# A change to a kernel

A Trainium2 kernel in raw Bass. Each change is traced through the code before it is run; then its result is given, and at the end why.

## The inputs

From the reference program:

~~~python
kernel_name = 'mk_prb_d1_jaxref_r8_7f3f34'
~~~

The reference program's inputs, by name, type and shape:

~~~text
L0_attn_X: float32 [8, 512, 128]
L0_attn_W_q: float32 [128, 128]
L0_attn_W_k: float32 [32, 128]
L0_attn_W_v: float32 [32, 128]
L0_attn_W_o: float32 [128, 128]
L0_ffn_centroids: float32 [8, 128]
L0_ffn_gamma: float32 [8, 128]
L0_ffn_beta: float32 [8, 128]
L0_ffn_W1: float32 [8, 512, 128]
L0_ffn_b1: float32 [8, 512]
L0_ffn_W2: float32 [8, 128, 512]
L0_ffn_b2: float32 [8, 128]
~~~

## The kernel

This version passes the check below. Parts that the changes do not touch are left out, as marked.

~~~python
from contextlib import ExitStack
import numpy as np
import concourse.bass as bass
from concourse import mybir
F32 = mybir.dt.float32
BF16 = mybir.dt.bfloat16
I32 = mybir.dt.int32
ALU = mybir.AluOpType
ACT = mybir.ActivationFunctionType
AX = mybir.AxisListType.X
P = 128
NB = 8
NI = 4
NK = NB * NI
S = 512
D = 128
NH = 16
NG = 4
NS = NB * NG
E = 8
# ... lines 21 to 23 left out
NT = (NK * P + E * (P - 1)) // P
ROW = 1168
# ... lines 26 to 29 left out
XW = D + 4
C_TOK, C_RS = D, D + 1
NY = NK * P + NT * P
# ... lines 33 to 47 left out
SCO = [512, 0, 1536, 1024, 2560, 2048, 3584, 3072, 4608, 4096]
NU = 10
CUTS = [(4, 0), (8, 1), (8, 3), (10, 2)]
CUT = [0, 1, 3, 2]
LAST = 2
W = 5
SO, PO, OO, HO = 12, 17, 20, 21
VO = [0, 1, 2, 1]
ROUTE = 16
STATS = {3: 1, 4: 2, 5: 4, 6: 5, 7: 6}
NORM = {1: 3, 2: 4, 3: 7, 4: 8, 5: 10, 6: 11, 7: 12}
# ... lines 59 to 67 stand in the diff
def prob(h, j):
    o = 4096 + 512 * (h % 2) + 256 * (h // 2) if j == 2 else (2048 if j else 0) + 512 * h + (384 if j == 3 else 0)
    return o, S - j * P
def add(table, s, item):
    table.setdefault(s, []).append(item)
def plan():
    t = {k: {} for k in ("stats var inv norm fill rope xnT rsc xrT K Q V ops resid route weights scatter load xn in up dn out mx split sc mT "
# ... lines 75 to 98 stand in the diff
        add(t["var"], s, i)
    for i, s in ((2, 1), (3, 5), (4, 9), (5, 12)):
        add(t["inv"], s, i)
    for b in range(1, NB):
        add(t["norm"], NORM[b], b)
        add(t["rope"], ROPE[b], b)
        add(t["xnT"], NORM[b] + 2, b)
        add(t["rsc"], NORM[b] + 3, b)
        for kind, after in (("xrT", 4), ("K", 5), ("V", 5), ("Q", 6)):
            add(t[kind], ROPE[b] + after, b)
    for n in range(NG, NS):
        for par in range(2):
            add(t["ops"], W * n - 8 + par + (3 if n == NG else 0), (n, par))
    for i in range(12):
        add(t["route"], ROUTE + i // 3, i)
    for i in range(4):
        add(t["weights"], ROUTE + 5, i)
    for i in range(3):
        add(t["load"], TILES - 3, i)
    for k in range(NK):
        add(t["scatter"], SCAT + k * 5 // 6, k)
    for b in range(NB):
        add(t["resid"], 4 * W * b + 26, b)
    cost = {"mx": 0.23, "sc": 0.08, "xnT": 0.6, "rsc": 1.0, "xrT": 0.6, "K": 0.4, "Q": 0.5, "V": 1.0, "mT": 0.2, "wo": 1.0}
    for s in range(TILES):
        load = sum(c * len(t[kind].get(s, [])) for kind, c in cost.items())
        load += sum((1.0, 0.8, 0.55, 0.3)[j] for n, j in t["pv"].get(s, []))
        for i in range(int(max(0, 1.8 - load) / 0.22)):
            add(t["fill"], s, i)
    tiles(t)
    return t
def misc_uses(t, first, last):
    uses = []
    def use(kind, s, after, items):
        uses.extend((kind, i, s, s + after) for i in items)
    for s in range(first, last):
        for b in t["wo"].get(s, []):
            use("wo", s, 1 if b < NB - 1 else LAST_S, [b])
        use("mT", s, 0, t["mT"].get(s, []))
        use("xT", s, 0, t["in"].get(s, []))
        use("rsc", s, 0, t["rsc"].get(s, []))
        use("xnT", s, 0, t["xnT"].get(s, []))
        use("rt", s, 2, [0 for i in t["route"].get(s, []) if i == 3])
# ... lines 142 to 157 stand in the diff
            return None
        got[kind, i] = (m, held[m][1])
        held[m] = (out, (kind, i))
    return got
def tiles(t):
    cost = {"up": 4, "dn": 4, "in": 1, "wo": 4, "Ot": 2, "aT": 2}
    def load(s):
        return (sum(c * len(t[kind].get(s, [])) for kind, c in cost.items())
                + sum((4, 3, 2, 1)[j] for n, j in t["pv"].get(s, [])))
    def place(kind, item, s):
        while True:
            add(t[kind], s, item)
            if load(s) <= 8 and assign(misc_uses(t, s - 6, s + 6), False):
                return s
            t[kind][s].pop()
            s += 1
    pace = (END - TILES) / NT
    turn, up, dn = TILES - 1, TILES - 2, TILES - 2
    out = [TILES - 9] * 4
    for i in range(NT + 1):
        if i < NT:
            turn = place("in", i, max(turn + 1, TILES + int(pace * i), out[i] + 5))
            add(t["xn"], turn - 2, i)
        if i > 0:
            dn = place("dn", i - 1, up + 3)
            add(t["out"], dn + 2, i - 1)
            out.append(dn + 2)
        if i < NT:
            up = place("up", i, max(turn + 1, up + 2))
PLAN = plan()
FIRST = [(kind, 0, -1, -1) for kind in ("xrT", "K", "Q", "V", "xnT", "rsc")]
PLACE = assign(FIRST + misc_uses(PLAN, 0, LAST_S), True)
LENT = [use for use, (m, before) in PLACE.items() if m == 3][-1]
def at(kind, section):
    return PLAN[kind].get(section, [])
def build(nc, X_d, wq_d, wkv_d, wo_d, cen_d, w0_d, tab_d, cst_d, pad_d, blank_d, out_d):
    with ExitStack() as ctx:
        def sb(name, shape, dt=F32):
            return ctx.enter_context(nc.sbuf_tensor(name, shape, dt))
        def ps(name, shape, dt=F32):
            return ctx.enter_context(nc.psum_tensor(name, shape, dt))
        def dram(name, shape, dt=F32):
            return nc.dram_tensor(name, shape, dt, kind="Internal").ap()
        def sem(name):
            return ctx.enter_context(nc.semaphore(name))
        xs_d = dram("xs_d", (NT * P, XW))
        ys_d = dram("ys_d", (NY, D))
        od = [dram(f"od{b}", (NG, P, S)) for b in range(NB)]
        rd = [dram(f"rd{b}", (P, 64)) for b in range(NB)]
        qd = [dram(f"qd{b}", (2, 3, 64, S), BF16) for b in range(NB)]
        kd = [dram(f"kd{b}", (3, 32, S), BF16) for b in range(NB)]
# ... lines 209 to 217 left out
        wo = sb("wo", [P, P])
# ... lines 219 to 222 left out
        X = sb("X", [P, NK, D])
        xh = sb("xh", [P, NK, XW])
        xr = sb("xr", [P, NK, D])
# ... lines 226 to 234 left out
        V = sb("V", [P, NK, NG, 32])
        PT = [sb(f"PT{i}", [P, NU * 512]) for i in range(2)]
        st1 = sb("st1", [P, NK, 6])
        mv1 = sb("mv1", [P, NK, 2])
        rs1, nb1, vr1 = (sb(n, [P, NK]) for n in ("rs1", "nb1", "vr1"))
        mx = sb("mx", [P, 2, 2, 2, NI])
        nm = sb("nm", [P, 2, 2, 2, 2, NI], BF16)
        mT = sb("mT", [32, 2, P], BF16)
        O = sb("O", [P, 2, S])
        den = sb("den", [P, S])
        rc = sb("rc", [P, 64])
        att = sb("att", [P, NI, D])
        rden = sb("rden", [P, NI, 4])
        attT = sb("attT", [P, 2, S])
        wt = [sb(f"wt{i}", [P, ROW])[:, :] for i in range(4)]
        xt = [sb(f"xt{i}", [P, XW])[:, :] for i in range(3)]
        tid = sb("tid", [P, 4], I32)
        hT = sb("hT", [P, 2, P])
        h1 = sb("h1", [P, 2, 4, P])
        yt = sb("yt", [P, 2, D])
        sc = sb("sc", [P, NK, E])
        smx, sam, alpha, ea = (sb(n, [P, NK]) for n in ("smx", "sam", "alpha", "ea"))
        eq, oh, tot, incl = (sb(n, [P, NK, E]) for n in ("eq", "oh", "tot", "incl"))
        ohb = sb("ohb", [P, NK, E], BF16)
        cmpn = sb("cmpn", [P, E, 32])
        ntl, tend, tst = (sb(n, [P, E]) for n in ("ntl", "tend", "tst"))
        cmpt = sb("cmpt", [P, NT, E])
        et = sb("et", [P, NT])
        posf = sb("posf", [P, NK])
        posi = sb("posi", [P, NK], I32)
        widx = sb("widx", [P, NT], I32)
        MX = [ps(f"MX{i}", [P, 512]) for i in range(3)]
        SC = [ps(f"SC{i}", [P, 512]) for i in range(2)]
        MI = [ps(f"MI{i}", [P, 512]) for i in range(3)]
        l_x = [sem(f"l_x{b}") for b in range(NB)]
        l_c, l_t, l_w, l_w0, zx = sem("l_c"), sem("l_t"), sem("l_w"), sem("l_w0"), sem("zx")
        l_pad0 = sem("l_padk")
        v_warm, p_f, a_t, v_r, a_u, v_o = (sem(n) for n in ("v_warm", "p_f", "a_t", "v_r", "a_u", "v_o"))
        g_clr, ld_q0, ld_first = sem("g_clr"), sem("ld_q0"), sem("ld_first")
        l_pad = [sem(f"l_pad{u}") for u in range(2)]
        ld_op = [sem(f"ld_op{u}") for u in range(2)]
        ld_m = [sem(f"ld_m{q}") for q in range(2)]
        ld_att = [sem(f"ld_att{u}") for u in range(2)]
        ld_rc, ld_den, st_rd, st_k, st_q = sem("ld_rc"), sem("ld_den"), sem("st_rd"), sem("st_k"), sem("st_q")
        st_o = [sem(f"st_o{q}") for q in range(2)]
        ld_wt = [sem(f"ld_wt{i}") for i in range(4)]
        ld_xt = [sem(f"ld_xt{i}") for i in range(3)]
        st_y = [sem(f"st_y{i}") for i in range(2)]
        st_x, st_out = sem("st_x"), sem("st_out")
        ld_yg = [sem(f"ld_yg{b}") for b in range(NB)]
        p_xrT, p_K, p_Q, p_V, p_xnT, p_rsc = (sem(n) for n in ("p_xrT", "p_K", "p_Q", "p_V", "p_xnT", "p_rsc"))
        p_mx, p_sc, p_mT, p_pv, p_wo = (sem(n) for n in ("p_mx", "p_sc", "p_mT", "p_pv", "p_wo"))
        p_Ot, p_aT, p_rt, p_xT, p_up, p_dn = (sem(n) for n in ("p_Ot", "p_aT", "p_rt", "p_xT", "p_up", "p_dn"))
        v_bn, v_ag, v_var, v_rcp, v_rs, v_n0 = (sem(n) for n in ("v_bn", "v_ag", "v_var", "v_rcp", "v_rs", "v_n0"))
        v_rope, v_v2, v_rs2 = (sem(n) for n in ("v_rope", "v_v2", "v_rs2"))
        v_kr, v_k2, v_qr, v_q2, v_V, v_sc = (sem(n) for n in ("v_kr", "v_k2", "v_qr", "v_q2", "v_V", "v_sc"))
        v_mx, v_nm, v_rc, v_attn, v_acc, v_rden, v_att = (sem(n) for n in (
            "v_mx", "v_nm", "v_rc", "v_attn", "v_acc", "v_rden", "v_att"))
        v_rt, v_smx, v_oh, v_alpha, v_tot, v_rtm, v_pos, v_widx = (sem(n) for n in (
            "v_rt", "v_smx", "v_oh", "v_alpha", "v_tot", "v_rtm", "v_pos", "v_widx"))
        v_hT, v_y, v_fin = (sem(n) for n in ("v_hT", "v_y", "v_fin"))
        a_sqrt, a_con, a_xrT, a_k0, a_k1, a_q0, a_q1 = (sem(n) for n in (
# ... lines 297 to 309 stand in the diff
            if was == "fill":
                return None
            if was in ("aT",):
                return a_aT, 1
            if was in ("Ot",):
                return v_att, j - (NS - NG) + 1
            return {"xrT": a_xrT, "K": v_kr, "Q": v_qr, "V": v_V, "xnT": a_xnT, "rsc": v_sc, "wo": v_acc, "mT": a_mT,
                    "rt": v_rtm, "xT": v_hT, "dn": v_y, "pv": a_O}[was], j + 1
        def normed(b):
            return (v_n0, 4) if b == 0 else (a_n, 4 * b)
        def roped(b):
# ... lines 321 to 334 left out
        def acted(t):
            return 16 * (t // 2 + 1)
        def sync_program(e):
            def load_x(b):
                e.dma_start(X[:, NI * b:NI * b + NI, :], X_d[b].rearrange("(i p) d -> p i d", p=P)).then_inc(l_x[b], 16)
# ... lines 340 to 358 left out
            def operands(n, par):
# ... lines 360 to 371 left out
                for r, a, m in KRUNS:
                    e.dma_start(Kop[o + r:o + r + 8 * m, u, g, :],
                                k[a, :, g, :].unsqueeze(0).to_broadcast([m, 8, S])).then_inc(ld_op[n % 2], 16)
# ... lines 375 to 377 left out
            def heads(n):
                b, g, u = n // NG, n % NG, n // NG % 2
                e.wait_ge(a_O, n + 1)
                e.dma_start(od[b][g], O[:, n % 2, :]).then_inc(st_o[n % 2], 16)
# ... lines 382 to 395 left out
            def load_sums(b):
# ... lines 397 to 399 left out
                src = rd[b].rearrange("(k j) t -> k (j t)", j=8).unsqueeze(1).to_broadcast([NH, 8, S])
                e.dma_start(den[:, :], src).then_inc(ld_den, 16)
            def load_tile(t):
                e.wait_ge(st_x, 16 * NK)
                if t >= 3:
                    e.wait_ge(p_xT, t - 2)
                    e.wait_ge(g_tid, t - 2)
# ... lines 407 to 410 left out
            for t, s in ((wkv, wkv_d), (wq, wq_d), (cen, cen_d), (wo, wo_d)):
                e.dma_start(t[:, :], s).then_inc(l_w, 16)
            for b in range(1, NB):
# ... lines 414 to 426 left out
            for s in range(LATE):
# ... lines 428 to 436 left out
                    store_sums(b)
                for b in at("dload", s):
                    load_sums(b)
                for t in at("in", s - 1):
                    if t + 3 < NT:
                        load_tile(t + 3)
                for t in at("load", s):
                    load_tile(t)
                for n, par in at("ops", s):
                    operands(n, par)
# ... lines 447 to 459 stand in the diff
            e.wait_ge(zx, 16)
        def tensor_program(e):
            def claim(kind, i):
                m = emptied(kind, i)
                if m is not None:
                    e.wait_ge(*m)
                return bank(kind, i)
            def turn_n(b):
                o = claim("xnT", b)
                e.wait_ge(*normed(b))
                for i in range(NI):
                    t = e.transpose(o[:, i * P:i * P + P], xh[:, NI * b + i, 0:D], idf)
# ... lines 472 to 500 left out
            def max_unit(n, j):
                b, g, u, k = n // NG, n % NG, n // NG % 2, NU * n + j
                par, blocks = MXU[j]
                half = slice(64 * par, 64 * par + ROWS)
# ... lines 505 to 511 left out
                if k >= 3:
                    e.wait_ge(v_mx, 16 * ((k - 3) // NU) + MXC[(k - 3) % NU + 1])
                for r, i, o in blocks:
                    w = (i + 1) * P
                    t = e.matmul(MX[k % 3][:, o:o + w], queries(n, half, r, 1, i * P, i * P + P)[:, 0, :],
# ... lines 517 to 526 left out
            def score_unit(n, j):
                b, g, u, q, k = n // NG, n % NG, n // NG % 2, n % 2, NU * n + j
                par, blocks = SCU[j]
                half = slice(64 * par, 64 * par + ROWSM)
# ... lines 531 to 538 left out
                if k == 1:
                    e.wait_ge(*read_out(*LENT))
                for r, m, i, o in blocks:
                    w = S - i * P
                    t = e.matmul(SC[k % 2][:, o:o + m * w].rearrange("p (h s) -> p h s", s=w),
# ... lines 544 to 546 left out
            def value_unit(n, j):
                b, g, q = n // NG, n % NG, n % 2
                e.wait_ge(*probs(n, j))
                if j == 0:
                    if g == 0:
                        e.wait_ge(v_V, b + 1)
                    claim("pv", n)
                for h in range(4):
                    o, w = prob(h, j)
                    t = e.matmul(bank("pv", n)[32 * h:32 * h + 32, j * P:S], V[:, NI * b + j, g, :], PT[q][:, o:o + w],
                                 start=(j == 0), stop=(j == LAST), skip_group_check=True)
                t.then_inc(p_pv, 1)
            def product(b):
                u = b % 2
                o = claim("wo", b)
                if b < NB - 1:
# ... lines 563 to 565 left out
                for i in range(NI):
                    t = e.matmul(o[:, i * P:i * P + P], attT[:, u, i * P:i * P + P], wo[:, :], start=True, stop=True)
                t.then_inc(p_wo, 1)
            def turn_heads(n):
                q = n % 2
                o = claim("Ot", n)
                e.wait_ge(a_O, n + 1)
                for i in range(NI):
                    t = e.transpose(o[:, i * P:i * P + P], O[:, q, i * P:i * P + P], idf)
                t.then_inc(p_Ot, 1)
            def turn_att():
                o = claim("aT", NB - 1)
                e.wait_ge(v_att, NG)
                for i in range(NI):
                    t = e.transpose(o[:, i * P:i * P + P], att[:, i, :], idf)
                t.then_inc(p_aT, 1)
            def counts():
                o = claim("rt", 0)
                flat = ohb[:, :, :].rearrange("p k c -> p (k c)")
                e.wait_ge(v_oh, 1)
                e.matmul(o[:, 0:256], trib[:, :], flat, start=True, stop=True)
                e.matmul(o[:, 256:512], oneb[:, :], flat, start=True, stop=True).then_inc(p_rt, 1)
            def tile_in(t):
                o = claim("xT", t)
                e.wait_ge(g_xt, t + 1)
                e.transpose(o[:, 0:P], xt[t % 3][:, 0:D], idf).then_inc(p_xT, 1)
            def tile_up(t):
                w = wt[t % 4]
                o = claim("up", t)
                e.wait_ge(v_hT, t + 1)
                for c in range(4):
                    m = e.matmul(o[:, c * P:c * P + P], w[:, C_W1 + c * P:C_W1 + c * P + P], hT[:, t % 2, :],
                                 start=True, stop=True)
                m.then_inc(p_up, 1)
            def tile_down(t):
                w = wt[t % 4]
                o = claim("dn", t)
                e.wait_ge(a_h, 4 * t + 4)
                for c in range(4):
                    m = e.matmul(o[:, 0:D], h1[:, t % 2, c, :], w[:, C_W2 + c * P:C_W2 + c * P + P], start=(c == 0),
                                 stop=(c == 3))
                m.then_inc(p_dn, 1)
            def first_operands(x):
                if x == 0:
                    e.wait_ge(l_w0, 16)
                    e.wait_ge(a_xrT, 1)
                e.matmul(MX[x][:, :], w0[:, x * P:x * P + P], xrT[:, :], start=True, stop=True).then_inc(p_f, 1)
            def busy(o, m):
                for i in range(m):
                    e.matmul(o[:, :], warm[:, 0:P], warm[:, :], start=True, stop=True)
            e.wait_ge(v_warm, 1)
            busy(SC[0], 24)
# ... lines 618 to 626 left out
            busy(SC[0], 6)
            project_v(0)
            router(0)
            for s in range(LAST_S):
                if at("fill", s) and s < SO - 2:
                    busy(SC[0], len(at("fill", s)))
                units = at("mx", s)
                scores = at("sc", s)
# ... lines 635 to 639 left out
                for b in at("wo", s):
# ... lines 641 to 662 left out
                for n, j in at("pv", s):
# ... lines 664 to 666 left out
                for n in at("Ot", s):
                    turn_heads(n)
                for b in at("aT", s):
                    turn_att()
                if at("fill", s) and ("fill", s) in PLACE:
                    busy(claim("fill", s), len(at("fill", s)))
        def vector_program(e):
            def stats(b):
                e.wait_ge(l_x[b], 16)
                for k in range(NI * b, NI * b + NI):
                    e.bn_stats(st1[:, k, :], X[:, k, :]).then_inc(v_bn, 1)
# ... lines 678 to 680 left out
            def variance(i):
                if i < 5:
                    b0, b1 = INV[i]
                    ks = slice(NI * b0, NI * b1)
                    e.wait_ge(v_ag, NI * b1)
                    e.tensor_scalar(rs1[:, ks], mv1[:, ks, 1], EPS, None, ALU.add).then_inc(v_var, 1)
                else:
                    e.wait_ge(v_rs, 4)
                    e.tensor_tensor(vr1[:, :], rs1[:, :], rs1[:, :], ALU.mult).then_inc(v_v2, 1)
                    e.wait_ge(v_v2, 1)
                    e.tensor_tensor(vr1[:, :], vr1[:, :], mv1[:, :, 1], ALU.mult).then_inc(v_v2, 1)
                    e.wait_ge(v_v2, 2)
                    e.tensor_scalar(xh[:, :, C_RS], vr1[:, :], EPS, None, ALU.add).then_inc(v_var, 1)
            def invert(i):
                e.wait_ge(a_sqrt, i)
                if i == 5:
                    e.reciprocal(xh[:, :, C_RS], xh[:, :, C_RS]).then_inc(v_rs2, 1)
                    return
                b0, b1 = INV[i]
                ks = slice(NI * b0, NI * b1)
                r = rs1[:, ks]
                e.reciprocal(r, r).then_inc(v_rcp, 1)
                e.wait_ge(v_rcp, i)
                e.scalar_tensor_tensor(out=nb1[:, ks], in0=mv1[:, ks, 0], scalar=-1.0, in1=r, op0=ALU.mult,
                                       op1=ALU.mult).then_inc(v_rs, 1)
            def norm0():
                for k in range(NI):
                    e.tensor_scalar(xh[:, k, 0:D], X[:, k, :], mv1[:, k, 0:1], rs1[:, k:k + 1], ALU.subtract,
                                    ALU.mult).then_inc(v_n0, 1)
            def rope0():
                v = xh[:, 0:NI, 0:D].rearrange("p i (c two) -> p i c two", two=2)
# ... lines 712 to 715 left out
                e.tensor_tensor(lo, xe, cosT, ALU.mult).then_inc(v_rope, 1)
                e.tensor_tensor(rt[:, :, :], xo, sinT, ALU.mult).then_inc(v_rope, 1)
                e.wait_ge(v_rope, 2)
                e.tensor_tensor(lo, lo, rt[:, :, :], ALU.subtract).then_inc(v_rope, 1)
                e.tensor_tensor(hi, xe, sinT, ALU.mult).then_inc(v_rope, 1)
                e.wait_ge(v_rope, 3)
                e.tensor_tensor(rt[:, :, :], xo, cosT, ALU.mult).then_inc(v_rope, 1)
# ... lines 723 to 746 left out
            def take_scores(b):
                e.wait_ge(p_rsc, b + 1)
                e.tensor_copy(sc[:, NI * b:NI * b + NI, :],
                              bank("rsc", b)[:, 0:NI * E].rearrange("p (i c) -> p i c", i=NI)).then_inc(v_sc, 1)
            def first_rest(x):
                m = w0[:, 3 * P + (2 if x else 0):3 * P + (3 if x else 1)]
                e.wait_ge(a_t, x + 1)
                e.scalar_tensor_tensor(out=scratch[:, x, :], in0=halves[:, 0, x, :], scalar=m, in1=MX[x][:, :],
                                       op0=ALU.mult, op1=ALU.add).then_inc(v_r, 1)
            def first_part(x):
                m = w0[:, 3 * P + (3 if x else 1):3 * P + (4 if x else 2)]
                e.wait_ge(a_u, x + 1)
                e.scalar_tensor_tensor(out=KQ0[:, x, :], in0=halves[:, 1, x, :], scalar=m, in1=scratch[:, x, :],
                                       op0=ALU.mult, op1=ALU.add).then_inc(v_o, 1)
            def max_unit(n, j):
# ... lines 762 to 766 left out
                for r, i, c in blocks:
                    w = (i + 1) * P
                    o = MX[k % 3][:, c:c + w]
                    e.tensor_tensor_reduce(o, o, cst[:, K_MASK + S - w:K_MASK + S], 1.0, -3e38, ALU.add, ALU.max,
                                           mx[:, q, par, r, i:i + 1]).then_inc(v_mx, 1)
            def split_max(n):
                q = n % 2
                e.wait_ge(v_mx, 16 * n + 16)
                if n >= 2:
                    e.wait_ge(p_mT, n - 1)
                e.tensor_scalar(nm[:, q, :, 0, :, :], mx[:, q, :, :, :], -1.0, None, ALU.mult).then_inc(v_nm, 1)
                e.wait_ge(v_nm, 2 * n + 1)
                e.scalar_tensor_tensor(out=nm[:, q, :, 1, :, :], in0=mx[:, q, :, :, :], scalar=-1.0,
                                       in1=nm[:, q, :, 0, :, :], op0=ALU.mult, op1=ALU.subtract).then_inc(v_nm, 1)
            def divide(n):
                g, i = n % NG, n - (NS - NG)
                v = bank("Ot", n)[:, :].rearrange("p (i h c) -> p i h c", i=NI, h=4)
                e.wait_ge(p_Ot, i + 1)
                if i >= 1:
                    e.wait_ge(v_att, i)
                e.reciprocal(rden[:, :, :], v[:, :, :, 8]).then_inc(v_rden, 1)
                e.wait_ge(v_rden, i + 1)
                e.tensor_tensor(att[:, :, 32 * g:32 * g + 32].rearrange("p i (h d) -> p i h d", h=4), v[:, :, :, 0:8],
                                rden[:, :, :].unsqueeze(3).to_broadcast([P, NI, 4, 8]), ALU.mult).then_inc(v_att, 1)
            def mix(b):
                u = b % 2
                e.wait_ge(ld_att[u], 16 * (b // 2 + 1))
                e.wait_ge(ld_den, 16 * (b + 1))
                e.tensor_tensor(attT[:, u, :], attT[:, u, :], den[:, :], ALU.mult).then_inc(v_attn, 1)
            def accumulate(b):
# ... lines 797 to 810 stand in the diff
            def take_tile(t):
                w = wt[t % 4]
                e.wait_ge(p_xT, t + 1)
                e.wait_ge(ld_wt[t % 4], 16 * (t // 4 + 1))
                if t >= 2:
                    e.wait_ge(p_up, t - 1)
                e.tensor_scalar(hT[:, t % 2, :], bank("xT", t)[:, 0:P], w[:, C_G:C_G + 1], w[:, C_B:C_B + 1], ALU.mult,
                                ALU.add).then_inc(v_hT, 1)
            def take_y(t):
                w = wt[t % 4]
                e.wait_ge(p_dn, t + 1)
                if t >= 2:
                    e.wait_ge(st_y[t % 2], acted(t - 2))
                e.tensor_tensor(yt[:, t % 2, :], bank("dn", t)[:, 0:D], w[:, C_B2:C_B2 + D], ALU.add).then_inc(v_y, 1)
            bc = lambda a: a.unsqueeze(2).to_broadcast([P, NK, E])
            kc = lambda o, n: cst[:, o:o + n]
            ie = lambda o: kc(o, E).unsqueeze(1).to_broadcast([P, NK, E])
            m = bank("rt", 0)
            ranks = m[:, 0:256].rearrange("p (k c) -> p k c", c=E)
            totals = m[:, 256:512].rearrange("p (k c) -> p k c", c=E)
            def route(i):
                if i == 0:
                    e.wait_ge(v_sc, NB)
                    e.tensor_reduce(smx[:, :], sc[:, :, :], AX, ALU.max).then_inc(v_smx, 1)
                    e.wait_ge(v_smx, 1)
                    e.tensor_tensor(eq[:, :, :], sc[:, :, :], bc(smx[:, :]), ALU.is_equal).then_inc(v_rt, 1)
                elif i == 1:
                    e.wait_ge(v_rt, 1)
                    e.scalar_tensor_tensor(out=eq[:, :, :], in0=eq[:, :, :], scalar=-8.0, in1=ie(K_IE8), op0=ALU.mult,
# ... lines 840 to 847 left out
                elif i == 4:
# ... lines 849 to 851 left out
                    e.reciprocal(alpha[:, :], ea[:, :]).then_inc(v_alpha, 1)
                    e.wait_ge(p_rt, 1)
                    e.tensor_copy(tot[:, :, :], totals).then_inc(v_tot, 1)
                elif i == 5:
                    e.wait_ge(v_tot, 1)
                    for c in range(E):
                        e.tensor_tensor_scan(incl[:, :, c], tot[:, :, c], kc(K_Z, NK), 0.0, ALU.add,
                                             ALU.add).then_inc(v_rt, 1)
                elif i == 6:
                    e.wait_ge(v_rt, 13)
                    e.tensor_tensor(cmpn[:, :, :], incl[:, NK - 1, :].unsqueeze(2).to_broadcast([P, E, 32]),
                                    kc(K_J, 32).unsqueeze(1).to_broadcast([P, E, 32]), ALU.is_gt).then_inc(v_rt, 1)
# ... lines 864 to 871 left out
                elif i == 8:
                    e.wait_ge(v_rt, 18)
                    e.scalar_tensor_tensor(out=incl[:, :, :], in0=tst[:, :].unsqueeze(1).to_broadcast([P, NK, E]),
                                           scalar=float(P), in1=incl[:, :, :], op0=ALU.mult, op1=ALU.add).then_inc(v_rt, 1)
                    e.wait_ge(v_rt, 19)
                    e.tensor_tensor(incl[:, :, :], ranks, incl[:, :, :], ALU.add).then_inc(v_rtm, 1)
                elif i == 9:
                    e.wait_ge(v_rtm, 1)
                    e.tensor_tensor(incl[:, :, :], incl[:, :, :], oh[:, :, :], ALU.mult).then_inc(v_rt, 1)
                    e.wait_ge(v_rt, 20)
                    e.tensor_reduce(posf[:, :], incl[:, :, :], AX, ALU.add).then_inc(v_rt, 1)
                elif i == 10:
                    e.wait_ge(v_rt, 21)
                    e.tensor_copy(posi[:, :], posf[:, :]).then_inc(v_pos, 1)
                    e.tensor_tensor(cmpt[:, :, :], kc(K_T, NT).unsqueeze(2).to_broadcast([P, NT, E]),
                                    tend[:, :].unsqueeze(1).to_broadcast([P, NT, E]), ALU.is_ge).then_inc(v_rt, 1)
                elif i == 11:
# ... lines 889 to 891 left out
                    e.tensor_scalar(et[:, :], et[:, :], float(E - 1), float(P), ALU.min, ALU.mult).then_inc(v_rt, 1)
# ... lines 893 to 895 left out
                    e.tensor_copy(widx[:, :], et[:, :]).then_inc(v_widx, 1)
# ... lines 897 to 919 left out
            for s in range(LAST_S):
# ... lines 921 to 947 left out
                    take_v(b)
                for b in at("wo", s - 1):
                    if b < NB - 1:
                        accumulate(b)
                for n in at("Ot", s - 1):
                    divide(n)
                for i in at("route", s):
                    route(i)
                for b in at("den", s):
                    e.wait_ge(ld_rc, 16 * (b + 1))
# ... lines 958 to 966 stand in the diff
                for k in range(NI * b, NI * b + NI):
                    e.activation(xh[:, k, 0:D], X[:, k, :], ACT.Identity, bias=nb1[:, k:k + 1],
                                 scale=rs1[:, k:k + 1]).then_inc(a_n, 1)
            def take_n(b):
                e.wait_ge(p_xnT, b + 1)
                if b >= 1:
                    e.wait_ge(p_rsc, b)
                e.activation(xnT[:, :], bank("xnT", b)[:, :], ACT.Copy).then_inc(a_xnT, 1)
            def take_r(b):
                e.wait_ge(p_xrT, b + 1)
# ... lines 977 to 999 left out
            def exp_unit(n, j):
# ... lines 1001 to 1004 left out
                e.activation(PT[q][:, SCO[j]:SCO[j] + 512], SC[k % 2][:, :], ACT.Exp, scale=SCALE).then_inc(a_ex, 1)
# ... lines 1006 to 1011 left out
            def max_rows(n):
# ... lines 1013 to 1015 left out
                    e.wait_ge(p_sc, scored(b - 2, g))
                for par in range(2):
                    rows = queries(n, slice(64 * par + ROWS, 64 * par + ROWSM), 0, 2, 0, S)
                    e.dma_start(rows.rearrange("p r (i s) -> p (r i) s", s=P),
                                mT[16 * par:16 * par + 16, q, :]).then_inc(ld_m[q], 16)
            def take_heads(n):
                q = n % 2
                e.wait_ge(p_pv, 4 * n + 4)
                if 2 <= n < NS - NG + 2:
                    e.wait_ge(st_o[q], 16 * (n // 2))
                elif n >= 2:
                    e.wait_ge(p_Ot, n - 2 - (NS - NG) + 1)
                e.activation(O[:, q, :], bank("pv", n)[:, :], ACT.Copy).then_inc(a_O, 1)
            def relu(t):
                w = wt[t % 4]
                e.wait_ge(p_up, t + 1)
                if t >= 2:
                    e.wait_ge(p_dn, t - 1)
                for c in range(4):
                    e.activation(h1[:, t % 2, c, :], bank("up", t)[:, c * P:c * P + P], ACT.Relu,
                                 bias=w[:, C_B1 + c:C_B1 + c + 1]).then_inc(a_h, 1)
            def root(i):
                e.wait_ge(v_var, i)
                if i < 5:
                    ks = slice(NI * INV[i][0], NI * INV[i][1])
                    e.activation(rs1[:, ks], rs1[:, ks], ACT.Sqrt).then_inc(a_sqrt, 1)
                else:
                    e.activation(xh[:, :, C_RS], xh[:, :, C_RS], ACT.Sqrt).then_inc(a_sqrt, 1)
            def first_round(x):
                e.wait_ge(p_f, x + 1)
                e.activation(halves[:, 0, x, :], MX[x][:, :], ACT.Copy).then_inc(a_t, 1)
# ... lines 1047 to 1066 left out
            for o in (0, 64):
                for r, a, m in KRUNS:
                    e.dma_start(ko[o + r:o + r + 8 * m, :],
                                k0[a].unsqueeze(0).to_broadcast([m, 8, 4 * S])).then_inc(ld_first, 16)
# ... lines 1071 to 1074 left out
            for s in range(LAST_S):
# ... lines 1076 to 1079 left out
                for n, j in at("sc", s):
# ... lines 1081 to 1091 left out
                for n in at("O", s):
# ... lines 1093 to 1103 left out
                for b in at("aT", s):
                    e.wait_ge(p_aT, 1)
                    e.wait_ge(p_wo, b - 1)
                    e.activation(attT[:, b % 2, :], bank("aT", b)[:, :], ACT.Copy).then_inc(a_aT, 1)
# ... lines 1108 to 1110 left out
        def gpsimd_program(e):
            def rope(b):
                v = xh[:, NI * b:NI * b + NI, 0:D].rearrange("p i (c two) -> p i c two", two=2)
# ... lines 1114 to 1121 left out
                e.tensor_tensor(lo, xe, cosT, ALU.mult).then_inc(g_rope, 1)
                e.tensor_tensor(rt[:, :, :], xo, sinT, ALU.mult).then_inc(g_rope, 1)
                e.wait_ge(g_rope, c + 2)
                e.tensor_tensor(lo, lo, rt[:, :, :], ALU.subtract).then_inc(g_rope, 1)
                e.tensor_tensor(hi, xe, sinT, ALU.mult).then_inc(g_rope, 1)
                e.wait_ge(g_rope, c + 3)
                e.tensor_tensor(rt[:, :, :], xo, cosT, ALU.mult).then_inc(g_rope, 1)
                e.wait_ge(g_rope, c + 5)
                e.tensor_tensor(hi, hi, rt[:, :, :], ALU.add).then_inc(g_rope, 1)
            def mask(n, units, j):
                o, w = (4096, 256) if j == 2 else (prob(0, j)[0], 512)
                o, w = o // P, w // P
                blk = PT[n % 2].rearrange("p (k s) -> p k s", s=P)[:, o:o + 3 * w + 1:w, :]
                e.wait_ge(a_ex, NU * n + units)
                e.affine_select(out=blk, in_=blk, compare_op=ALU.is_ge, fill=0.0, base=0, pattern=[[0, 4], [1, P]],
                                channel_multiplier=-1).then_inc(g_mask, 1)
            def weights(t):
                if t == 0:
                    e.wait_ge(v_widx, 1)
                e.indirect_dma_start(out=wt[t % 4], out_offset=None, in_=tab_d, in_offset=bass.IndirectOffsetOnAxis(
                    ap=widx[:, t:t + 1], axis=0)).then_inc(ld_wt[t % 4], 16)
            def scatter(k):
                if k == 0:
                    e.wait_ge(v_pos, 1)
                    e.wait_ge(zx, 16)
                    e.wait_ge(v_rs2, 1)
                    e.wait_ge(g_clr, 3)
                e.indirect_dma_start(out=xs_d, out_offset=bass.IndirectOffsetOnAxis(ap=posi[:, k:k + 1], axis=0),
                                     in_=xh[:, k, :], in_offset=None).then_inc(st_x, 16)
            def norm_tile(t):
                x = xt[t % 3]
                e.wait_ge(ld_xt[t % 3], 16 * (t // 3 + 1))
                if t >= 4:
                    e.wait_ge(st_y[t % 2], acted(t - 4))
                e.tensor_copy(tid[:, t % 4:t % 4 + 1], x[:, C_TOK:C_TOK + 1]).then_inc(g_tid, 1)
                e.tensor_scalar(x[:, 0:D], x[:, 0:D], x[:, C_RS:C_RS + 1], None, ALU.mult).then_inc(g_xt, 1)
            def residual(b):
# ... lines 1159 to 1164 stand in the diff
                e.indirect_dma_start(out=ys_d, out_offset=bass.IndirectOffsetOnAxis(ap=tid[:, t % 4:t % 4 + 1], axis=0),
                                     in_=yt[:, t % 2, :], in_offset=None).then_inc(st_y[t % 2], 16)
                if t + 4 < NT:
                    weights(t + 4)
            e.memset(V[:, :, :, :], 1.0).then_inc(g_clr, 1)
            e.memset(xh[:, :, D + 2:D + 4], 0.0).then_inc(g_clr, 1)
            e.wait_ge(l_t, 16)
            e.tensor_copy(xh[:, :, C_TOK], cst[:, K_TOK:K_TOK + NK]).then_inc(g_clr, 1)
            e.wait_ge(a_q0, 1)
            for r, part in enumerate(QPART):
                if part == 0:
                    for o in (0, 64):
                        e.dma_start(Qop[o + 8 * r:o + 8 * r + 8, 0, :, :], qp[o:o + 64, 0, :]).then_inc(ld_q0, 16)
            for s in range(LAST_S):
                for n, j in at("sc", s):
                    for units, keys in CUTS:
                        if j + 1 == units:
                            mask(n, units, keys)
                for t in at("xn", s):
                    norm_tile(t)
                for t in at("out", s):
                    tile_out(t)
                for t in at("weights", s):
                    weights(t)
                for b in at("resid", s):
                    residual(b)
                for b in at("rope", s):
# ... lines 1192 to 1197 stand in the diff
        block.vector(vector_program)
        block.scalar(scalar_program)
        block.gpsimd(gpsimd_program)
def kernel(**inputs):
    import concourse.bacc as bacc
    from concourse.bass_utils import run_bass_kernel_spmd
    a = {k[3:]: np.asarray(v) for k, v in inputs.items()}
    f32 = np.float32
    tab = np.zeros((E, P, ROW), f32)
    tab[:, :, C_W1:C_W1 + F] = a["ffn_W1"].transpose(0, 2, 1)
    tab[:, :, C_W2:C_W2 + F] = a["ffn_W2"].transpose(0, 2, 1).reshape(E, 4, P, D).transpose(0, 2, 1, 3).reshape(E, P, F)
# ... lines 1209 to 1211 left out
    tab[:, :, C_B2:C_B2 + D] = a["ffn_b2"][:, None, :]
# ... lines 1213 to 1225 left out
    cst[:, K_T:K_T + NT] = np.arange(NT)
    cst[:, K_P] = p
    cst[:, K_TOK:K_TOK + NK] = np.arange(NK)[None, :] * P + p[:, None]
# ... lines 1229 to 1231 left out
    for o in (0, 64):
        for i, (qpart, kpart) in enumerate(zip(QPART, KPART)):
            rows = slice(o + 8 * i, o + 8 * i + 8)
# ... lines 1235 to 1239 left out
    blank = np.zeros((NT * P, XW), f32)
    blank[:, C_TOK] = NK * P + np.arange(NT * P)
    arrays = {
        "X": a["attn_X"],
        "wq": a["attn_W_q"].reshape(NH // 2, 2, 8, D).transpose(3, 1, 2, 0).reshape(D, P),
        "wkv": np.concatenate([a["attn_W_k"].reshape(NG, 8, D).transpose(2, 1, 0).reshape(D, 32),
                               a["attn_W_v"].T], axis=1),
        "wo": a["attn_W_o"].T,
        "cen": a["ffn_centroids"].T,
        "w0": w0,
        "tab": tab.reshape(E * P, ROW),
# ... lines 1251 to 1256 left out
    args = [nc.dram_tensor(k, v.shape, mybir.dt.from_np(v.dtype), kind="ExternalInput").ap() for k, v in arrays.items()]
    out = nc.dram_tensor("out", (NB, S, D), F32, kind="ExternalOutput").ap()
# ... lines 1259 to 1261 left out
~~~

## The check

Each version is built for the chip and then run in the instruction-level simulator with its race detector on. The run must end, and the outputs must be finite and agree with the reference within bounds. A version can fail by a data race, a semaphore race, a deadlock, NaN or inf, wrong values, a read of memory that it has not written, or a refusal by the build. The simulator fills memory that was never written with NaN and refuses most reads of bytes that still belong to an earlier tile. The race detector takes semaphore waits and drains, with what follows from them, as order. Queue order serves between TensorE's matmuls and transposes, except in the row-tile case below; on another engine it does not order a compute instruction's write after an earlier compute instruction's read, whatever the distance. It also counts as data races, when nothing orders them, two engines on one PSUM bank and 32-partition quadrant, reads included; two matmuls from different row tiles of one tiling mode into one bank and quadrant; and two Pool instructions in which different Q7 cores both read or both write the same 16 partitions, the cores being counted from each operand's start partition. A wait on an engine's compute instruction covers its earlier compute instructions. Most reads of SBUF or PSUM bytes last written under another tensor's name are refused, padding included.

## Change 1, to the kernel above

~~~diff
--- before.py
+++ after.py
@@ -59,9 +59,12 @@
 ROPE = {1: 4, 2: 7, 3: 10, 4: 15, 5: 18, 6: 21, 7: 24}
 SCAT = 26
 TILES = 56
-END = W * NS + 13
-LATE = END + 12
-LAST_S = LATE + 12
+END = W * NS - 9
+SE = {NS - 1: W * NS + 7}
+VE, OE = [3, 5, 5, 5], 5
+LATE = W * NS + 15
+LAST_S = LATE + 2
+HALVED = (5, 6)
 BLANK = 4
 INV = {1: (0, 1), 2: (1, 3), 3: (3, 5), 4: (5, NB)}
 INVERTED = {b: i for i, (b0, b1) in INV.items() for b in range(b0, b1)}
@@ -75,24 +78,26 @@
                          "pv O od rc den dload mix wo Ot aT").split()}
     for n in range(NS):
         b, g = n // NG, n % NG
+        so = SE.get(n, W * n + SO)
         for j in range(NU):
             add(t["mx"], W * n + j // 2, (n, j))
-            add(t["sc"], W * n + SO + j // 2, (n, j))
+            add(t["sc"], so + j // 2, (n, j))
         add(t["split"], W * n + 4, n)
         add(t["mT"], W * n + 6, n)
+        last = n == NS - 1
         for j in (0, 1, 3, 2):
-            add(t["pv"], W * n + PO + VO[j], (n, j))
-        add(t["O"], W * n + OO, n)
+            add(t["pv"], so + (VE[j] if last else PO - SO + VO[j]), (n, j))
+        add(t["O"], so + (OE if last else OO - SO), n)
         if b < NB - 1:
             add(t["od"], W * n + HO, n)
             if g == NG - 1:
                 for kind, after in (("rc", 3), ("den", 6), ("dload", 9), ("mix", 12), ("wo", 13)):
                     add(t[kind], W * n + HO + after, b)
         else:
-            add(t["Ot"], W * n + HO, n)
+            add(t["Ot"], so + (OE + 1 if last else HO - SO), n)
             if g == NG - 1:
-                add(t["aT"], W * n + HO + 2, b)
-                add(t["wo"], W * n + HO + 3, b)
+                add(t["aT"], so + OE + 2, b)
+                add(t["wo"], so + OE + 3, b)
     for b in range(3, NB):
         add(t["stats"], STATS[b], b)
     for i, s in ((3, 2), (4, 6), (5, 9)):
@@ -142,16 +147,18 @@
         for kind, after in (("xrT", 0), ("K", 1), ("Q", 1), ("V", 0)):
             use(kind, s, after, t[kind].get(s, []))
         use("dn", s, 1, t["dn"].get(s, []))
-        use("pv", s, OO - PO, [n for n, j in t["pv"].get(s, []) if j == 0])
+        use("pv", s, OO - PO, [n for n, j in t["pv"].get(s, []) if j == 0 and n < NS - 1])
+        use("pv", s, OE - VE[0], [n for n, j in t["pv"].get(s, []) if j == 0 and n == NS - 1])
         use("up", s, 1, t["up"].get(s, []))
         use("Ot", s, 1, t["Ot"].get(s, []))
         use("aT", s, 0, t["aT"].get(s, []))
         use("fill", s, 0, [s for i in t["fill"].get(s, []) if i == 0 and s >= SO - 2])
     return uses
 def assign(uses, patient):
-    held, got = [(-9, None)] * 4, {}
+    held, got = [(-9, None)] * 7, {}
     for kind, i, s, out in uses:
-        m = min(range(4 if out < SO - 1 else 3), key=lambda m: held[m][0])
+        free = [0, 1, 2] + [3] * (out < SO - 1) + [4, 5, 6] * (s > W * NS)
+        m = min(free, key=lambda m: held[m][0])
         if held[m][0] >= s and kind == "fill":
             continue
         if held[m][0] >= s and not patient:
@@ -297,13 +304,16 @@
             "a_sqrt", "a_con", "a_xrT", "a_k0", "a_k1", "a_q0", "a_q1"))
         a_n, a_xnT, a_ex, a_mT, a_O = (sem(n) for n in ("a_n", "a_xnT", "a_ex", "a_mT", "a_O"))
         a_al, a_h, a_aT = (sem(n) for n in ("a_al", "a_h", "a_aT"))
+        g_fin, g_prod = sem("g_fin"), sem("g_prod")
         g_rope, g_mask, g_res, g_xt, g_tid = (sem(n) for n in ("g_rope", "g_mask", "g_res", "g_xt", "g_tid"))
         def bank(kind, i):
             m = PLACE[kind, i][0]
-            return SC[1] if m == 3 else MI[m]
+            return MI[m] if m < 3 else SC[1] if m == 3 else MX[m - 4]
         def emptied(kind, i):
-            before = PLACE[kind, i][1]
-            return None if before is None else read_out(*before)
+            m, before = PLACE[kind, i]
+            if before is None:
+                return (v_mx, 16 * NS) if m >= 4 else None
+            return read_out(*before)
         def read_out(was, j):
             if was in ("up",):
                 return a_h, 4 * j + 4
@@ -447,13 +457,14 @@
             e.wait_ge(st_y[0], acted(NT - 1))
             e.wait_ge(st_y[1], acted(NT - 2))
             e.wait_ge(g_res, NB)
-            for b in range(NB):
+            for b in HALVED + tuple(b for b in range(NB) if b not in HALVED):
                 e.dma_start(xh[:, NI * b:NI * b + NI, 0:D],
                             ys_d[b * S:b * S + S, :].rearrange("(i p) d -> p i d", p=P)).then_inc(ld_yg[b], 16)
             for b in range(NB):
-                if b == NB - 1:
-                    e.wait_ge(v_acc, NB)
-                e.wait_ge(v_fin, NI * (b + 1))
+                if b in HALVED:
+                    e.wait_ge(g_fin, HALVED.index(b) + 1)
+                else:
+                    e.wait_ge(v_fin, NI * (b + 1 - sum(c < b for c in HALVED)))
                 e.dma_start(out_d[b].rearrange("(i p) d -> p i d", p=P),
                             X[:, NI * b:NI * b + NI, :]).then_inc(st_out, 16)
             e.wait_ge(st_out, 16 * NB)
@@ -797,14 +808,10 @@
                 xv = X[:, NI * b:NI * b + NI, :].rearrange("p i d -> p (i d)")
                 e.wait_ge(p_wo, b + 1)
                 e.wait_ge(g_res, b + 1)
-                if b == NB - 1:
-                    e.wait_ge(v_fin, NK)
                 e.tensor_tensor(xv, bank("wo", b)[:, :], xv, ALU.add).then_inc(v_acc, 1)
             def blend(b):
                 e.wait_ge(ld_yg[b], 16)
-                if b < NB - 1:
-                    e.wait_ge(v_acc, b + 1)
-                e.wait_ge(g_res, b + 1)
+                e.wait_ge(v_acc, b + 1)
                 for k in range(NI * b, NI * b + NI):
                     e.scalar_tensor_tensor(out=X[:, k, :], in0=xh[:, k, 0:D], scalar=alpha[:, k:k + 1], in1=X[:, k, :],
                                            op0=ALU.mult, op1=ALU.add).then_inc(v_fin, 1)
@@ -958,9 +965,12 @@
                     e.reciprocal(rc[:, :], rc[:, :]).then_inc(v_rc, 1)
                 for b in at("mix", s):
                     mix(b)
-                if 0 <= s - LATE < NB:
-                    blend(s - LATE)
+                if s == LATE:
+                    for b in range(NB - 1):
+                        if b not in HALVED:
+                            blend(b)
             accumulate(NB - 1)
+            blend(NB - 1)
         def scalar_program(e):
             def norm(b):
                 e.wait_ge(v_rs, INVERTED[b])
@@ -1159,6 +1169,14 @@
                 x = X[:, NI * b:NI * b + NI, :]
                 e.wait_ge(*normed(b))
                 e.tensor_tensor(x, x, xh[:, NI * b:NI * b + NI, 0:D], ALU.add).then_inc(g_res, 1)
+            def blend(b):
+                ks = slice(NI * b, NI * b + NI)
+                y = xh[:, ks, 0:D]
+                e.wait_ge(ld_yg[b], 16)
+                e.tensor_tensor(y, y, alpha[:, ks].unsqueeze(2).to_broadcast([P, NI, D]), ALU.mult).then_inc(g_prod, 1)
+                e.wait_ge(g_prod, HALVED.index(b) + 1)
+                e.wait_ge(v_acc, b + 1)
+                e.tensor_tensor(X[:, ks, :], X[:, ks, :], y, ALU.add).then_inc(g_fin, 1)
             def tile_out(t):
                 e.wait_ge(v_y, t + 1)
                 e.wait_ge(g_tid, t + 1)
@@ -1192,6 +1210,8 @@
                     rope(b)
                 for k in at("scatter", s):
                     scatter(k)
+            for b in HALVED:
+                blend(b)
         block = ctx.enter_context(nc.Block())
         block.sync(sync_program)
         block.tensor(tensor_program)
~~~

### Trace

1. The hunks, in order.
 - Constants: END 173→151, LATE 185→175, LAST_S 197→177; SE, VE, OE, HALVED are new.
 - `plan`: times of sc, pv, O, Ot, aT, wo for head group 31.
 - `misc_uses`/`assign`: bank holding for pv 31, and three more banks (4, 5, 6) when `s > W * NS`.
 - `bank`/`emptied`: those banks are MX[0..2], first claim waits `v_mx, 16 * NS`.
 - sync tail: order of ys loads, waits on g_fin and v_fin.
 - `accumulate`/`blend` on vector: two waits dropped, order changed.
 - vector loop: all blends at `s == LATE`, blend(7) last.
 - gpsimd: new `blend` for b = 5, 6 after its loop; semaphores g_fin, g_prod.

2. Group 31 times. `SE` gives 155+12 = 167, the same as W*n+SO. Scores run in 167..171, pv j=0 at 170, j=1,3,2 at 172, O at 172, Ot 173, aT 174, wo 175. All lie below 177. pv 30 occupies 167..169, so the `p_pv` order is kept. `take_heads(31)` waits p_Ot 2, and Ot 29 is at 166. Vector divides at 174 and scalar copies aT at 174. No cycle here.

3. Lent MX banks. Can PE write MX while vector still reads it? The last mx units are at 155+4 = 159. The first claim has `before is None` and m >= 4, so it waits v_mx 512, which is 16 increments times 32 groups. That closes both the read and the old row-tile matmuls; later claims use `read_out`.

4. Blend on gpsimd. xh is loaded by DMA, with `ld_yg[b]` waited. alpha was written by vector before v_widx, which gpsimd waits for in `weights(0)`, and a wait covers the engine's earlier instructions. The product is followed by `wait_ge(g_prod, ...)`, X by `wait_ge(v_acc, b + 1)`. All operands are SBUF and start at partition 0, so each Q7 core keeps its own partitions. The Trainium skill's GPSIMD page asks for a semaphore only where another core's partitions are read; there is one anyway.

5. Counts. Vector blends 0,1,2,3,4,7. Sync waits v_fin 4,8,12,16,20 and, for b=7, 4*(8-2)=24. g_fin is 1, 2. The dropped g_res wait follows from v_acc, since accumulate waits g_res. Closed.

6. Do all expert tiles still fit before the shorter loops end? NT = (4096+1016)//128 = 39, pace = 95/39 = 2.436. But `place("in", i, max(turn + 1, TILES + int(pace * i), out[i] + 5))` with out = dn+2 forces in(i) ≥ dn(i-4)+7. Undelayed, dn is in+4, so at best 4 tiles take 11 sections; pace is not the limit.

7. Limits on `place`. Load per section up to 160: pv gives 4,4,2 at s mod 5 = 2,3,4; wo gives 4 at 69, 89, 109, 129, 149, and later at 169 and 175; limit 8. Banks up to 160: pv holds one in mod 2,3,4,0, mT one in mod 1, so two remain; wo(b) takes one more in its section and the next. up and dn hold two sections each, in holds one.

8. By hand, (in, up; dn):
 - t0: 56, 57; 60. t1: 58, 59; 62. t2: 61, 63; 66. t3: 64, 65; 68.
 - t4: in 67. up from 68: load 8 there, 69 has wo, so 70; dn 73.
 - t5: 71, 72; 75. t6: 74, 75; 78. t7: 77, 79; 82. t8: 80, 81; 84. t9: 83, 85; 88.
 - t10: 86, 87; 91. t11: 90, 91; 94. t12: 93, 95; 98. t13: 96, 97; 100. t14: 99, 100; 103.
 - t15: 102, 104; 107. t16: 105, 106; 110. t17: 108, 111; 114. t18: 112, 113; 116. t19: 115, 116; 119.
 - t20: 118, 120; 123. t21: 121, 122; 125. t22: 124, 125; 128. t23: 127, 130; 133. t24: 131, 132.
 t24 stands exactly 60 after t5, and 60 is a multiple of both 5 and 20. The lower bound for in(25), 132, differs from t6's shifted 133, but 132 and 133 are both at load 8, so 134 results as before.

9. Continuing: t28 143, 145; 148. t29 146, 147; 151. t30 150, 151; 154. t31 153, 155; 158. t32 156, 157; 160. t33 159, 160; 163.

10. Beyond 160 banks are plentiful, so only load and spacing bind.
 - t34: in max(160, 154+7) = 161, up 162, dn 165.
 - t35: in 158+7 = 165, up 166, dn from 169: load there is 2+4, so 170.
 - t36: in 160+7 = 167, up 168, dn 171.
 - t37: in from 170: load 4+4 is full, so 171; up from 172: pv load 6, so 173; dn 176.
 - t38: in 172 (165+7), up 175 (wo load 4 plus 4), dn 178. Its out is 180, and out of t37 is 178.

11. Are sections 178 and 180 ever walked? Tensor, vector, scalar and gpsimd walk `range(LAST_S)`, at most 176. After the tensor loop nothing follows; after gpsimd's loop only `for b in HALVED: blend(b)`. So `tile_down(38)`, `tile_out(37)` and `tile_out(38)` are never issued. Before the change the limit was 197.

12. Consequence. Sync ends with `e.wait_ge(st_y[0], acted(NT - 1))`, acted(38) = 16*20 = 320. Even tiles 0..36 give 19*16 = 304. Sync stops, so no ys load is issued and no `ld_yg` arrives. Vector stops at section 175 in `blend(0)`, gpsimd in `blend(5)`.

13. How much does it depend on exact hand placement? The last out must be at most 176, and the trace gives 180. Even had the tiles fitted by one or two sections, vector's `if s == LATE` at 175 waits ld_yg, which needs every take_y; a dn 37 taken at 176 or later would stand behind that wait on its own queue. The lines that call take_y are left out, but the missing `tile_out` alone decides.

14. Weighing. The MX lending and gpsimd blend close by `v_mx, 16 * NS`, `g_prod` and `v_acc`. The fault met first is the tile schedule running past LAST_S, certain on every schedule. Forecast: the run hangs with sync waiting for st_y[0]. The remaining doubt is an arithmetic slip in the hand placement.

Verdict before the run: it deadlocks (chance of passing: 14 in 100).

### Result

The version deadlocked.

~~~text
DeadlockException: Deadlock detected!
simulate(): machine quiescent with 6 timeline(s) still parked — deadlock:
  Core 0: SP is stuck at I-824 (EventSemaphore, just before kernel.py:461): st_y0 (Sem145) is 304 and must be >= 320. Everything found on this core that adds to it has run; PL I-8385 (DMACopy, kernel.py:1183) is the last in program order.
  Core 0: DVE is stuck at I-6011 (EventSemaphore, just before kernel.py:816): ld_yg0 (Sem149) is 0 and must be >= 16. SP I-827 (DMACopy, kernel.py:461) would add 16, but comes 3 instructions after I-824, where SP is stuck.
  Core 0: PL is stuck at I-8387 (TensorTensor, kernel.py:1176): ld_yg5 (Sem154) is 0 and must be >= 16. SP I-825 (DMACopy, kernel.py:461) would add 16, but comes 1 instruction after I-824, where SP is stuck.
  Core 0: PE is stuck at I-8404 (EventSemaphore, just after kernel.py:616): barrier_Pool_Activation_PE_DVE_SP_release (Sem97) is 0 and must be >= 1. PL I-8411 (EventSemaphore) would add 4, but comes 9 instructions after I-8387, where PL is stuck.
  Core 0: ACT is stuck at I-8402 (EventSemaphore, just after kernel.py:1045): barrier_Pool_Activation_PE_DVE_SP_release (Sem97) is 0 and must be >= 1. PL I-8411 (EventSemaphore) would add 4, but comes 9 instructions after I-8387, where PL is stuck.
~~~

## Trying a fix

Steps 10 to 12 found it. The message's `st_y0` 304 against 320 is SP's wait, short of tile 38's scatter. `LAST_S` = 177 ends the loops before its planned output; `LATE` = 175 also precedes late `take_y` calls. Both limits must follow the placed tiles.

~~~diff
--- before.py
+++ after.py
@@ -63,5 +63,5 @@
 SE = {NS - 1: W * NS + 7}
 VE, OE = [3, 5, 5, 5], 5
-LATE = W * NS + 15
+LATE = W * NS + 25
 LAST_S = LATE + 2
 HALVED = (5, 6)
~~~

`LATE` becomes 185 and `LAST_S` 187, past the traced last down section 178 and output section 180, so vector queues every `take_y` before its blends and gpsimd issues both last outputs. Group 31's sections, the lent MX banks and the divided blends stay. The margin covers a small slip in the hand placement. The new risk is the tail, never run so far: the gpsimd blends, their counts and the final stores. Their printed waits appear complete. Chance of passing: 86 in 100.

The patched version passed the check.

The check passes, so the tail has now run in the simulator, though not on a chip. The patch cures the fault: both missing outputs lie inside the loops. `LATE` returns to its old value of 185, which gives up that part of the shortening; `END`, the lent banks and the divided blends stay. That `take_y` calls come after 175 is likely, resting on left-out lines. The new limits are again constants set by hand, not computed from the placed tiles, so a later change to the schedule can outrun them again.

## Why change 1 failed

The deciding rule comes from the code: an item scheduled past the loop's range emits nothing. `out[i] + 5`, with four entries at the head of `out`, holds the tile pace back whatever `END` asks for. Before the change, `LAST_S` 197 and `LATE` 185 left room for the last tiles. A chip would hang too, since no instruction adds the last 16 (not run).

The trace in hindsight. The forecast was right, and steps 10 to 12 decided it. The first message settles the doubt in step 14 about a slip only for tile 38; it does not show `st_y[1]`, so the missing out of tile 37 rests on the count. Step 13 leans on left-out calls of `take_y`, as it says. The MX lending and gpsimd blend of steps 3 and 4 are untouched by the repair, and the patched version passed with them.

To carry over. When a change shortens the section range of a Python-built schedule, place the last items by hand under every spacing bound, such as slot reuse, and check that each lands inside the loops and before any wait that needs it.
